# A change to a kernel

A Trainium2 kernel in Tile. Each change is traced through the code before it is run; then its result is given, and at the end why.

## The inputs

From the reference program:

~~~python
kernel_name = 'mk_adaln_d1_jaxref_r8_563a82'
_drawn_inputs = setup_inputs
def setup_inputs(seed: int=0):
    np.random.seed(seed)
    _w = jnp.asarray
    def _L0_attn_setup():
        import jax, jax.numpy as jnp
        import numpy as np
        D_HEAD = 64
        MASK_FILL = -1000000.0
        key = jax.random.key(seed)
        ks = jax.random.split(key, 5)
        batch, seq, d_model, n_heads, d_head = (4, 256, 128, 16, D_HEAD)
        bound_qkv = float(np.sqrt(6.0 / (d_model + n_heads * d_head)))
        bound_out = float(np.sqrt(6.0 / (d_head + n_heads * d_model)))
        return {'resid': jax.random.normal(ks[0], (batch, seq, d_model), dtype=jnp.float32), 'W_Q': jax.random.uniform(ks[1], (d_model, n_heads, d_head), jnp.float32, -bound_qkv, bound_qkv), 'W_K': jax.random.uniform(ks[2], (d_model, n_heads, d_head), jnp.float32, -bound_qkv, bound_qkv), 'W_V': jax.random.uniform(ks[3], (d_model, n_heads, d_head), jnp.float32, -bound_qkv, bound_qkv), 'W_out': jax.random.uniform(ks[4], (d_head, n_heads, d_model), jnp.float32, -bound_out, bound_out), 'b_out': jnp.zeros((d_model,), dtype=jnp.float32)}
    _L0_attn_in = _L0_attn_setup()
    def _L0_ffn_setup():
        import jax, jax.numpy as jnp
        import numpy as np
        from jax import lax
        D = 128
        H = 512
        E = 8
        TOPK = 2
        key = jax.random.key(seed)
        ks = jax.random.split(key, 7)
        s = 0.02
        return {'x': jax.random.normal(ks[0], (2, 256, D), dtype=jnp.float32), 'W1': jax.random.normal(ks[1], (E, D, H), dtype=jnp.float32) * s, 'b1': jnp.zeros((E, H), dtype=jnp.float32), 'W2': jax.random.normal(ks[2], (E, H, D), dtype=jnp.float32) * s, 'b2': jnp.zeros((E, D), dtype=jnp.float32), 'Wr': jax.random.normal(ks[3], (D, E), dtype=jnp.float32) * s, 'br': jnp.zeros((E,), dtype=jnp.float32)}
    _L0_ffn_in = _L0_ffn_setup()
    _L0_c = _w((lambda *s: np.random.randn(*s).astype(np.float32) * 0.05)(16, 128))
    _L0_wmod = _w((lambda *s: np.random.randn(*s).astype(np.float32) * 0.05)(128, 6 * 128) * 128 ** (-0.5))
    _d = {'L0_attn_resid': _L0_attn_in['resid'], 'L0_attn_W_Q': _L0_attn_in['W_Q'], 'L0_attn_W_K': _L0_attn_in['W_K'], 'L0_attn_W_V': _L0_attn_in['W_V'], 'L0_attn_W_out': _L0_attn_in['W_out'], 'L0_attn_b_out': _L0_attn_in['b_out'], 'L0_ffn_W1': _L0_ffn_in['W1'], 'L0_ffn_b1': _L0_ffn_in['b1'], 'L0_ffn_W2': _L0_ffn_in['W2'], 'L0_ffn_b2': _L0_ffn_in['b2'], 'L0_ffn_Wr': _L0_ffn_in['Wr'], 'L0_ffn_br': _L0_ffn_in['br'], 'L0_c': _L0_c, 'L0_wmod': _L0_wmod}
    _x0 = _d['L0_attn_resid']
    _d['L0_attn_resid'] = jax.random.normal(jax.random.fold_in(jax.random.key(seed), 1), (16, 512, 128), dtype=_x0.dtype)
    del _x0
    return _d
def setup_inputs(seed=0):
    import zlib
    import numpy as np
    out = dict(_drawn_inputs(seed))
    spreads = {'L0_attn_b_out': (0.0, 0.338),
     'L0_ffn_b1': (0.0, 0.8),
     'L0_ffn_b2': (0.0, 0.487),
     'L0_ffn_br': (0.0, 0.46)}
    factors = {'L0_attn_W_Q': 8.0,
     'L0_attn_W_K': 8.0,
     'L0_attn_W_V': 4.134,
     'L0_attn_W_out': 4.081,
     'L0_ffn_W1': 5.97,
     'L0_ffn_W2': 5.39,
     'L0_ffn_Wr': 3.655}
    for name, (base, spread) in spreads.items():
        noise = np.random.default_rng([zlib.crc32(name.encode()), seed]).standard_normal(out[name].shape)
        drawn = base * np.exp(spread * noise) if base else spread * noise
        out[name] = jnp.asarray(drawn.astype(out[name].dtype))
    for name, factor in factors.items():
        out[name] = (out[name] * factor).astype(out[name].dtype)
    return out
~~~

## The kernel

This version passes the check below. Parts that the changes do not touch are left out, as marked.

~~~python
from contextlib import ExitStack
import concourse.bass as bass
import concourse.tile as tile
from concourse import mybir
from concourse._compat import with_exitstack
from concourse.bass import ts
from concourse.masks import make_causal_mask, make_identity
FP = mybir.dt.float32
I32 = mybir.dt.int32
AF = mybir.ActivationFunctionType
ALU = mybir.AluOpType
AX = mybir.AxisListType
P = 128
# ... lines 14 to 16 left out
def kernel_body(
    ctx: ExitStack,
    tc: tile.TileContext,
    resid: bass.AP,
    w_q: bass.AP,
    w_k: bass.AP,
    w_v: bass.AP,
    w_out: bass.AP,
    b_out: bass.AP,
    w1: bass.AP,
    b1: bass.AP,
    w2: bass.AP,
    b2: bass.AP,
    w_r: bass.AP,
    b_r: bass.AP,
    c: bass.AP,
    wmod: bass.AP,
    out: bass.AP,
):
    nc = tc.nc
    B, S, D = resid.shape
    NH, DH = w_q.shape[1:]
    E, _, HID = w1.shape
    assert D == P and 2 * DH == P and S == 512 and NH == 16 and E == 8
    NT = S // P
    NP = NH // 2
    VH = 2 if NH * DH > 512 else 1
# ... lines 44 to 50 stand in the diff
    NO_ROW = 1 << 24
    def tiles_after(g, elements):
        return 2 * elements * S // TT[g] + E - 1
    NST = [tiles_after(g, len(members)) for g, members in enumerate(GROUPS)]
    FRESH = [S // n for n in TT]
    ROWW = HID + NHC * D + D + NHC
    QSCALE = 1.0 / float(DH) ** 0.5
    const = ctx.enter_context(tc.tile_pool(name="const", bufs=1))
    work = ctx.enter_context(tc.tile_pool(name="work", bufs=2))
    small = ctx.enter_context(tc.tile_pool(name="small", bufs=3))
    ring = ctx.enter_context(tc.tile_pool(name="ring", bufs=4, space=bass.MemoryType.PSUM))
    def banks(name):
        return ring.tile([P, 2, 512], FP, tag="ring", name=name)
    def bank(name):
        return banks(name)[:, 0, :]
    rt = ctx.enter_context(tc.tile_pool(name="rt", bufs=1))
    dram = ctx.enter_context(tc.tile_pool(name="dram", bufs=1, space=bass.MemoryType.DRAM))
    ET = mybir.EngineType
    in_order = tc.manual_schedule(engines={ET.PE, ET.DVE, ET.Activation, ET.SP})
    in_order.__enter__()
    class Pinned:
        last, free = None, []
        def behind(self, ins, others):
            for other in others:
                tc.add_manual_dep(
                    ins,
# ... lines 77 to 94 left out
    x_tiles = {}
# ... lines 96 to 98 left out
        x_tiles[b] = x
    load_x(0)
    wmod_sb = work.tile([P, 6, D], FP, tag="pT", name="wmod_sb")
# ... lines 102 to 109 left out
    wo_sb = const.tile([P, NP, D], FP, name="wo_sb")
# ... lines 111 to 113 left out
    bo_sb = const.tile([P, D], FP, name="bo_sb")
# ... lines 115 to 121 left out
    ident = const.tile([P, P], FP, name="ident")
# ... lines 123 to 129 left out
    nc.scalar.activation(sg, c_sb, AF.Exp, scale=-1.0)
# ... lines 131 to 133 left out
    ps = bank("ps_scT")
# ... lines 135 to 137 left out
    ps = bank("ps_mod")
    for k, j in enumerate((0, 1)):
        nc.tensor.matmul(ps[:, k * B : (k + 1) * B], wmod_sb[:, j, :], scT, start=True, stop=True)
    modT = const.tile([P, 2, B], FP, name="modT")
    nc.vector.tensor_copy(modT.rearrange("p k b -> p (k b)"), ps[:, : 2 * B])
    nc.vector.tensor_scalar_add(modT[:, 1, :], modT[:, 1, :], 1.0)
    ps = bank("ps_gate")
# ... lines 145 to 158 left out
    ps = bank("ps_ss")
# ... lines 160 to 164 left out
    def gate_rows(b, k, name):
        ps = bank(f"ps_{name}_{b}")
        nc.tensor.matmul(ps[:, :D], ident[:, b : b + 1].to_broadcast([P, P]), gate_full[:, k * D : (k + 1) * D], start=True, stop=True)
        g = small.tile([P, D], FP, tag="gate", name=f"{name}_{b}", bufs=2)
        def copy():
            nc.scalar.copy(g, ps[:, :D])
            return g
        return copy
    gates = {}
    def gate_a(b):
        copy = gate_rows(b, 0, "ga")
        evictions.append(lambda: gates.update({b: copy()}))
    ps = bank("ps_b1")
# ... lines 178 to 180 left out
    wall = dram.tile([E * P, ROWW], FP, name="wall")
# ... lines 182 to 209 left out
    after = const.tile([P, P], FP, name="after")
# ... lines 211 to 231 left out
    evictions = []
    def layernorm(b, which, half_of):
        x = x_tiles[b]
        n = f"{b}_{which}"
        if half_of == 0:
            mv = small.tile([P, NT, nc.vector.BN_AGGR_DIM], FP, tag="mv", name=f"mv_{n}", bufs=2)
            rstd = small.tile([P, NT], FP, tag="rstd", name=f"rstd_{n}", bufs=2)
            xn = work.tile([P, NT, D], FP, tag="xn", name=f"xn_{n}")
            xn_tiles[b, which] = (xn, mv, rstd)
        xn, mv, rstd = xn_tiles[b, which]
        st = small.tile([P, 2, nc.vector.BN_STATS_DIM], FP, tag="st", name=f"st_{n}_{half_of}", bufs=2)
# ... lines 243 to 247 left out
            nc.vector.tensor_scalar_add(rstd, mv[:, :, 1], EPS)
    def deviation(b, which):
        _, _, rstd = xn_tiles[b, which]
        gpsimd.tensor_tensor(rstd, rstd, half, ALU.pow)
    def normalise(b, which, half_of):
        xn, mv, rstd = xn_tiles[b, which]
        for t in range(2 * half_of, 2 * half_of + 2):
            nc.vector.tensor_scalar(
                xn[:, t, :], x_tiles[b][:, t, :], mv[:, t, 0:1], rstd[:, t : t + 1], ALU.subtract, ALU.mult
            )
    def transposed(b, hT):
        xn, _, _ = xn_tiles.pop((b, 0))
# ... lines 260 to 267 stand in the diff
        ps = bank(f"ps_row_{b}")
        nc.tensor.matmul(ps[:, : 2 * D], ident[:, b : b + 1].to_broadcast([P, P]), shift_scale, start=True, stop=True)
        row = small.tile([P, 2 * D], FP, tag="row", name=f"row_{b}", bufs=2)
        row_tiles[b] = row
        evictions.append(lambda: nc.scalar.copy(row, ps[:, : 2 * D]))
    h2 = {}
    h2_rows = {b: dram.tile([S, D], FP, name=f"h2_rows_{b}") for b in range(B)}
    x_rows = {b: dram.tile([S, D], FP, name=f"x_rows_{b}") for b in range(B)}
    def in_rows(a):
        return a.rearrange("(t p) d -> p t d", p=P)
    def kept(a):
        return a.rearrange("(p t) d -> p t d", p=P)
    offs = {}
    def offset(b):
        _, mv, rstd = xn_tiles[b, 1]
        offs[b] = small.tile([P, NT], FP, tag="off", name=f"off_{b}", bufs=2)
        nc.vector.scalar_tensor_tensor(offs[b], mv[:, :, 0], -1.0, rstd, ALU.mult, ALU.mult)
    def second_norm(b):
        x = x_tiles[b]
        xn, _, rstd = xn_tiles.pop((b, 1))
        row = row_tiles.pop(b)
        off = offs.pop(b)
        for t in range(NT):
            gpsimd.tensor_scalar(
                xn[:, t, :], x[:, t, :], rstd[:, t : t + 1], off[:, t : t + 1], ALU.mult, ALU.add
            )
        full = [P, NT, D]
# ... lines 295 to 302 stand in the diff
    zT_tiles = {}
    pT_tiles = {}
    p_tiles = {}
    def project_qk(b, n):
        ps = banks(f"ps_qk_{b}_{n}")
        nc.tensor.matmul(ps[:, 0, :], wq_sb[:, ts(n, P)], hT1[b], start=True, stop=True)
        nc.tensor.matmul(ps[:, 1, :], wk_sb[:, ts(n, P)], hT1[b], start=True, stop=True)
        qk = work.tile([P, 2, S], FP, tag="qk", name=f"qk_{b}_{n}")
        qk_tiles[b, n] = qk
        evictions.append(lambda: nc.scalar.copy(qk, ps))
    def project_v(b, vh, half_of):
        if half_of == 0:
            v_tiles[b, vh] = work.tile([P, NT, VW], FP, tag="v", name=f"v_{b}_{vh}")
        v = v_tiles[b, vh]
        ps = banks(f"ps_v_{b}_{vh}_{half_of}")
        for k in range(2):
            t = 2 * half_of + k
            nc.tensor.matmul(ps[:, k, :], hT1[b][:, ts(t, P)], wv_sb[:, ts(vh, VW)], start=True, stop=True)
        evictions.append(lambda: nc.scalar.copy(v[:, 2 * half_of : 2 * half_of + 2, :], ps))
    def evict():
        while evictions:
            evictions.pop(0)()
    def scores(b, n, tiles):
        qk = qk_tiles[b, n]
        ps = banks(f"sc_{b}_{n}_{tiles[0]}")
        width = sum((i + 1) * P for i in tiles)
        p = work.tile([P, 2, width], FP, tag=f"p_{tiles[0]}", name=f"p_{b}_{n}_{tiles[0]}")
        off = 0
# ... lines 331 to 340 left out
    def masked_max(b, n, i):
        ps, p, r = p_tiles[b, n, i]
# ... lines 343 to 346 left out
        for j in range(2):
            nc.vector.tensor_tensor_reduce(
# ... lines 349 to 351 left out
                scale=-QSCALE,
# ... lines 353 to 357 left out
    def exps(b, n, i):
        _, p, r = p_tiles[b, n, i]
        nmax, den, _ = stats[b, n, i]
# ... lines 361 to 364 left out
    def divide(b, n, i):
        _, p, r = p_tiles[b, n, i]
        _, den, rden = stats.pop((b, n, i))
        nc.vector.reciprocal(rden, den)
        for j in range(2):
            gpsimd.tensor_scalar(p[:, j, r], p[:, j, r], rden[:, j : j + 1], 1.0, ALU.mult, ALU.mult)
    def transposes(b, n, tiles):
        if tiles[0] == NT - 1:
            pT_tiles[b, n] = work.tile([P, 2, NT, S], FP, tag="pT", name=f"pT_{b}_{n}")
        pT = pT_tiles[b, n]
        ps = banks(f"ps_pT_{b}_{n}_{tiles[0]}")
        copies = []
        off = 0
        for i in tiles:
            _, p, r = p_tiles.pop((b, n, i))
            at = r.start
            for j in range(2):
                for t in range(i + 1):
                    nc.tensor.transpose(
                        ps[:, j, off + t * P : off + (t + 1) * P], p[:, j, at + t * P : at + (t + 1) * P], ident
                    )
            copies.append((i, off))
            off += (i + 1) * P
        def copy():
            for i, off in copies:
                nc.vector.tensor_copy(
                    pT[:, :, : i + 1, ts(i, P)],
# ... lines 392 to 401 stand in the diff
                    ps[j * DH : (j + 1) * DH, t * P : S],
                    v[:, t, col + j * DH : col + (j + 1) * DH],
                    pT[:, j, t, t * P : S],
                    start=(t == 0),
                    stop=(t == NT - 1),
                )
        zT = work.tile([P, S], FP, tag="zT", name=f"zT_{b}_{n}", bufs=NP + 2)
        zT_tiles[b, n] = zT
        return lambda: nc.scalar.copy(zT, ps)
    def attend(cur, prev, nxt, beside=None):
        beside = beside or {}
        def do(what):
            for task in beside.get(what, ()):
                task()
        if cur:
            scores(*cur, (3,))
            scores(*cur, (2,))
            scores(*cur, (1, 0))
            for i in (3, 2):
                masked_max(*cur, i)
                exps(*cur, i)
        if prev:
# ... lines 424 to 429 stand in the diff
                masked_max(*cur, i)
                exps(*cur, i)
            divide(*cur, 2)
        if prev:
            z_copy()
        do("a")
        if cur:
            divide(*cur, 1)
        do("b")
        if cur:
            divide(*cur, 0)
            copy = transposes(*cur, (3,))
        do("units")
        if cur:
            copy()
# ... lines 445 to 453 stand in the diff
    def project_out(b, half_of):
        ps = bank(f"ps_o_{b}_{half_of}")
        attn_out[b, half_of] = ps
        for t in range(2 * half_of, 2 * half_of + 2):
            for n in range(NP):
                nc.tensor.matmul(
                    ps[:, ts(t % 2, D)],
                    zT_tiles[b, n][:, ts(t, P)],
                    wo_sb[:, n, :],
                    start=(n == 0),
                    stop=(n == NP - 1),
                )
    def projected(b, half_of):
        if half_of == 0:
            attn_sum[b] = work.tile([P, NT, D], FP, tag="o", name=f"o_{b}", bufs=1)
        ps = attn_out.pop((b, half_of))
        nc.vector.tensor_tensor(
# ... lines 471 to 476 stand in the diff
    def attended(b, half_of):
        x = x_tiles[b][:, 2 * half_of : 2 * half_of + 2, :]
        o = attn_sum[b][:, 2 * half_of : 2 * half_of + 2, :]
        gpsimd.tensor_tensor(o, o, gates[b].unsqueeze(1).to_broadcast([P, 2, D]), ALU.mult)
        gpsimd.tensor_tensor(x, x, o, ALU.add)
    logit_banks = {}
    def logits(b):
        ps = bank(f"ps_r_{b}")
        for t in range(NT):
            nc.tensor.matmul(ps[:, ts(t, E)], hT2[b][:, ts(t, P)], wr_sb, start=True, stop=True)
        logit_banks[b] = ps
    more = const.tile([P, B * NT, E], FP, name="more")
    weight = const.tile([P, 2, B * NT], FP, name="weight")
    chosen_by = {}
    def weights(b):
        ps = logit_banks.pop(b)
        lg = small.tile([P, NT, E], FP, tag="lg", name=f"lg_{b}", bufs=2)
        top = small.tile([P, NT, 8], FP, tag="top", name=f"top_{b}", bufs=2)
        wt, sel = (small.tile([P, NT, E], FP, tag=what, name=f"{what}_{b}", bufs=2) for what in ("wt", "sel"))
        chosen_by[b] = wt, sel
        full = [P, NT, E]
        ps3 = ps[:, : NT * E].rearrange("p (t e) -> p t e", e=E)
        nc.vector.tensor_tensor(lg, ps3, br_sb.unsqueeze(1).to_broadcast(full), ALU.add)
        for t in range(NT):
            nc.vector.max(top[:, t, :], lg[:, t, :])
        nc.vector.tensor_tensor(wt, lg, top[:, :, 0:1].to_broadcast(full), ALU.subtract)
        nc.vector.tensor_tensor(sel, lg, top[:, :, 1:2].to_broadcast(full), ALU.is_ge)
        nc.scalar.activation(wt, wt, AF.Exp)
    def share(b):
        wt, sel = chosen_by[b]
# ... lines 507 to 516 left out
        ps = bank(f"ps_hT2_{b}")
# ... lines 518 to 520 left out
    def in_parts(b, **parts):
        return {name: (lambda f=f, a=a: f(b, *a)) for name, (f, *a) in parts.items()}
    def starting(b):
        return in_parts(
            b,
            ln0=(layernorm, 0, 0),
            ln1=(layernorm, 0, 1),
            dev=(deviation, 0),
            norm0=(normalise, 0, 0),
            norm1=(normalise, 0, 1),
            hT=(first_hT,),
            v0=(project_v, 0, 0),
            v1=(project_v, 0, 1),
        )
    def finishing(b):
        return in_parts(
            b,
            ga=(gate_a,),
            o0=(project_out, 0),
            o1=(project_out, 1),
            add0=(projected, 0),
            add1=(projected, 1),
            x0=(attended, 0),
            x1=(attended, 1),
            row=(modulation_rows,),
            ln0=(layernorm, 1, 0),
            ln1=(layernorm, 1, 1),
# ... lines 548 to 553 stand in the diff
            share=(share,),
        )
    class Group:
        def __init__(self, g):
            def state(name, shape):
                t = rt.tile(shape, FP, tag=f"{name}_{g}", name=f"{name}_{g}")
                nc.gpsimd.memset(t, 0.0)
                return t
            self.room = state("room", [P, E])
            self.at = state("at", [P, E])
            self.ends = state("ends", [P, 1 + len(GROUPS[g]) * E])
            self.step = state("step", [P, len(GROUPS[g]), E])
            nc.gpsimd.memset(self.step[:, :, : E - 1], 1.0)
            nc.gpsimd.memset(self.step[:, :, E - 1 :], 1.0 - E)
    groups = [Group(g) for g in range(len(GROUPS))]
# ... lines 569 to 572 left out
    rows_of = {}
    def route(b):
        g = GROUP_OF[b]
        G = groups[g]
        i = b - GROUPS[g][0]
        at = slice(b * NT, (b + 1) * NT)
        full, both = [P, NT, E], [P, 2, NT, E]
        tiles = {}
        def tmp(name, shape, dtype=FP, bufs=1):
            tiles[name] = rt.tile(shape, dtype, tag=name, name=f"{name}_{b}", bufs=bufs)
            return tiles[name]
        def choose():
            wt, sel = chosen_by[b]
# ... lines 586 to 602 left out
        def count():
            ps = tiles["ps"] = bank(f"ps_count_{b}")[:, : E * (NT + 1)]
# ... lines 605 to 608 left out
        def rank():
            pos = tmp("upto", [P, E, NT + 1])
            nc.vector.tensor_copy(pos.rearrange("p e t -> p (e t)"), tiles["ps"])
            tiles["pos"] = pos[:, :, :NT].rearrange("p e t -> p t e")
            tiles["now"] = pos[:, :, NT]
        def extend():
# ... lines 615 to 640 left out
        def place():
# ... lines 642 to 645 left out
            nc.vector.tensor_tensor(pos, pos, tiles["to_new"].unsqueeze(1).to_broadcast(full), ALU.add)
            nc.vector.tensor_tensor(pos, pos, room, ALU.add)
        def pick():
            wt, _ = chosen_by.pop(b)
            chosen = tiles["chosen"]
            part = tmp("part", both)
            pos = tiles["pos"]
            nc.vector.tensor_tensor(part, chosen, pos.unsqueeze(1).to_broadcast(both), ALU.mult)
            where = tmp("where", [P, 2, NT])
            nc.vector.tensor_reduce(where, part, AX.X, ALU.add)
            slots_of[b] = tmp("slot", [P, 2, NT], I32, bufs=2)
            nc.vector.tensor_copy(slots_of[b], where)
            nc.vector.tensor_tensor(part, chosen, wt.unsqueeze(1).to_broadcast(both), ALU.mult)
            nc.vector.tensor_reduce(weight[:, :, at], part, AX.X, ALU.add)
        def carry_on():
            new = tiles["new"]
            kept_on = tmp("kept_on", [P, E])
            nc.vector.scalar_tensor_tensor(kept_on, new, 0.0, tiles["back"], ALU.is_equal, ALU.mult)
            nc.vector.tensor_tensor(G.at, tiles["to_new"], tiles["now"], ALU.add)
            nc.vector.tensor_tensor(G.at, G.at, kept_on, ALU.add)
            nc.vector.scalar_tensor_tensor(G.room, new, float(TT[g]), tiles["lack"], ALU.mult, ALU.subtract)
        def experts():
            past = tmp(f"past_{g}", [P, len(GROUPS[g]), E])
            flat = "p i e -> p (i e)"
            nc.vector.scalar_tensor_tensor(
                past.rearrange(flat), G.ends[:, 1:], tile_of, G.step.rearrange(flat), ALU.is_le, ALU.mult
# ... lines 672 to 681 stand in the diff
        if b == GROUPS[g][-1]:
            parts["experts"] = experts
        return parts
    def scattering(b):
        g = GROUP_OF[b]
        rows = [work.tile([P, NT, D + 1], FP, tag="rows", name=f"rows_{b}_{r}") for r in range(2)]
        for r in range(2):
            nc.sync.dma_start(out=rows[r][:, :, :D], in_=kept(h2_rows[b]))
        yield
        for r in range(2):
            gpsimd.iota(
                rows[r].bitcast(I32)[:, :, D],
                pattern=[[1, NT]],
                base=((b - GROUPS[g][0]) * 2 + r) * S,
                channel_multiplier=NT,
            )
            for t in range(NT):
                ins = gpsimd.call(
                    "indirect_dma_start",
                    True,
                    out=hs[g],
                    out_offset=bass.IndirectOffsetOnAxis(ap=slots_of[b][:, r, t : t + 1], axis=0),
                    in_=rows[r][:, t, :],
                    in_offset=None,
                )
                tc.declare_no_dep(ins.ins, group=f"scatter_{g}", reason="rows of their own")
                tc.add_to_no_dep_group(f"scatter_{g}", ins.ins)
                scattered.setdefault(g, []).append(ins.ins)
                yield
    def behind_all(ins, others, reason):
        for other in others:
            tc.add_manual_dep(
                ins,
                other.name,
                mybir.DependencyInfo(mybir.DependencyClass.Sync, mybir.DependencyReason.DATA),
                reason=reason,
# ... lines 718 to 738 stand in the diff
        for j in range(2):
            if k + j < len(TILES):
                g, s = TILES[k + j]
                load = nc.sync.dma_start(
                    out=row_blocks[k][:, j, : C[g]],
                    in_=hs[g][s * TT[g] : (s + 1) * TT[g], :].rearrange("(p c) d -> p c d", c=C[g]),
                )
                if s == 0:
                    behind_all(load.ins, scattered[g], "rows of slots")
    to_rows = {}
    def slot_rows(k):
        g, _ = TILES[k]
        h = row_blocks[k // 2 * 2][:, k % 2]
        ps = bank(f"ps_hs_{k}")
        for c in range(C[g]):
            nc.tensor.transpose(ps[:, ts(c, P)], h[:, c, :D], ident)
        hT = work.tile([P, TT[g]], FP, tag="hT1", name=f"hsT_{k}")
        nc.vector.tensor_copy(hT, ps[:, : TT[g]])
        to_rows[k] = small.tile([P, C[g]], I32, tag="to_rows", name=f"to_rows_{k}", bufs=16)
        nc.vector.tensor_copy(to_rows[k], h.bitcast(I32)[:, : C[g], D])
        return hT
    def slot_hidden(k, hT):
        n = TT[TILES[k][0]]
        wts = slot_weights(k)
        hid = work.tile([P, NHC, n], FP, tag="p_3", name=f"hid_{k}")
        ps = banks(f"ps_h_{k}")
# ... lines 765 to 777 left out
        ps = bank(f"ps_e_{k}")
# ... lines 779 to 795 left out
    sent = {}
    fetched_by = []
    def slot_send(k):
        g, _ = TILES[k]
        sent[k] = []
        for c in range(C[g]):
            ins = gpsimd.call(
# ... lines 803 to 805 left out
                out_offset=bass.IndirectOffsetOnAxis(ap=to_rows[k][:, c : c + 1], axis=0),
                in_=y_blocks[k // YB][:, k % YB, c, :],
                in_offset=None,
                bounds_check=2 * len(GROUPS[g]) * S - 1,
                oob_is_err=False,
            )
            sent[k].append(ins.ins)
            tc.declare_no_dep(ins.ins, group=f"result_{g}", reason="rows of their own")
            tc.add_to_no_dep_group(f"result_{g}", ins.ins)
            for fetch_ins in fetched_by:
                tc.declare_no_dep(ins.ins, fetch_ins, reason="rows of elements that are complete")
    def slots():
        n = len(TILES)
        hT = {0: slot_rows(0)}
        hid = {}
        for k in range(n + 1):
            if k % 2 == 0 and k + 6 < n:
                slot_load(k + 6)
            if k < n:
                hid[k] = slot_hidden(k, hT.pop(k))
            if k + 1 < n:
                hT[k + 1] = slot_rows(k + 1)
            if k > 1:
# ... lines 829 to 844 stand in the diff
            ins = gpsimd.dma_start(out=got, in_=rows).ins
            for k, sends in sent.items():
                if k < tiles_after(0, i + 1):
                    behind_all(ins, sends, "rows of this element")
                else:
                    for send in sends:
# ... lines 851 to 874 stand in the diff
        m = min(3, E - e)
        if m <= 0:
            return
        wts = work.tile([P, 3, ROWW], FP, tag="pT", name=f"dense_w_{e}_{len(blocks)}")
        for j in range(m):
            nc.sync.dma_start(out=wts[:, j, :], in_=wall[(e + j) * P : (e + j + 1) * P, :])
        dense_blocks.append(wts)
    def dense_hidden(e, wts, hT):
        halves = []
        for k in range(0, NHC, 2):
            hid = work.tile([P, 2, S], FP, tag=("qk", "p_3")[k // 2], name=f"dense_hid_{e}_{k}")
            halves.append(hid)
            ps = banks(f"ps_dh_{e}_{k}")
            for j in range(2):
                nc.tensor.matmul(ps[:, j, :], wts[:, ts(k + j, P)], hT, start=True, stop=True)
            for j in range(2):
                at = ROWW - NHC + k + j
                nc.scalar.activation(hid[:, j, :], ps[:, j, :], AF.Gelu, bias=wts[:, at : at + 1])
        return halves
    def dense_out(e, wts, hid, wt, y):
        ps = bank(f"ps_de_{e}")
        for t in range(NT):
            for k in range(NHC):
                nc.tensor.matmul(
                    ps[:, ts(t, D)],
                    hid[k // 2][:, k % 2, ts(t, P)],
# ... lines 901 to 904 left out
        o = work.tile([P, NT, D], FP, tag="xn", name=f"dense_o_{e}")
# ... lines 906 to 916 left out
    def dense(b, hT, x, wt):
        gb = gate_rows(b, 1, "gb")()
# ... lines 919 to 923 left out
        for e in range(E + 1):
            if e < E:
                hid[e] = dense_hidden(e, dense_blocks[e // 3][:, e % 3, :], hT)
            if e > 0:
                dense_out(e - 1, dense_blocks[(e - 1) // 3][:, (e - 1) % 3, :], hid.pop(e - 1), wt, y)
# ... lines 929 to 932 left out
        nc.vector.tensor_tensor(y, y, gb.unsqueeze(1).to_broadcast([P, NT, D]), ALU.mult)
        nc.vector.tensor_tensor(y, y, x, ALU.add)
        nc.sync.dma_start(out=in_rows(out[b]), in_=y)
    def dense_rest(b):
        h = work.tile([P, NT, D], FP, tag="hT1", name=f"rest_h_{b}")
        nc.sync.dma_start(out=h, in_=kept(h2_rows[b]))
        x = work.tile([P, NT, D], FP, tag="x", name=f"rest_x_{b}", bufs=3)
        nc.sync.dma_start(out=x, in_=in_rows(out[b]))
        hT = work.tile([P, S], FP, tag="hT2", name=f"rest_hT_{b}", bufs=1)
        ps = bank(f"ps_rest_{b}")
        for t in range(NT):
            nc.tensor.transpose(ps[:, ts(t, P)], h[:, t, :], ident)
        nc.scalar.copy(hT, ps)
        for _ in dense(b, hT, x, more[:, b * NT : (b + 1) * NT, :]):
            pass
    routes = {}
    scatters = []
    def take(tasks, n):
        for _ in range(n):
            if next(tasks, tasks) is tasks:
                return
    for part in starting(0).values():
        part()
    project_qk(0, 0)
    evict()
    pairs = [(b, n) for b in range(B) for n in range(NP)]
    BESIDE = {
        0: dict(units="f.ga f.o0", a="r.extend", b="r.place", c="r.pick r.carry f.add0", last="rows"),
        1: dict(units="f.o1", a="s.ln0", c="f.x0 s.ln1 1 f.add1", last="f.x1 s.dev"),
        2: dict(units="v0 f.row", a="s.norm0", b="s.norm1", c="2 f.ln0"),
# ... lines 963 to 971 stand in the diff
        if n == 0 and b + 1 < B and b + 1 not in x_tiles:
# ... lines 973 to 993 stand in the diff
                    of, name = word.split(".")
# ... lines 995 to 1041 stand in the diff
    nc.vector.tensor_scalar(most, most, 0.0, None, ALU.is_gt)
    ps = bank("ps_most")
    nc.tensor.matmul(ps[:, 0:1], ones, most, start=True, stop=True)
    some = const.tile([P, 1], I32, name="some")
    nc.vector.tensor_copy(some, ps[:, 0:1])
    with tc.If(nc.values_load(some[0:1, 0:1], min_val=0, max_val=P) > 0):
        for b in range(B):
            dense_rest(b)
_INS = [
    "L0_attn_resid",
    "L0_attn_W_Q",
    "L0_attn_W_K",
    "L0_attn_W_V",
# ... lines 1055 to 1065 left out
_OUTS = [((16, 512, 128), "float32")]
def kernel(**inputs):
# ... lines 1068 to 1074 left out
    for name in _INS:
        a = _np.ascontiguousarray(inputs[name])
        arrays[f"in_{name}_dram"] = a
        args.append(nc.dram_tensor(f"in_{name}_dram", a.shape, _mybir.dt.from_np(a.dtype), kind="ExternalInput").ap())
    for i, (shape, dtype) in enumerate(_OUTS):
        dt = _mybir.dt.from_np(_np.dtype(dtype))
        args.append(nc.dram_tensor(f"out_{i}_dram", shape, dt, kind="ExternalOutput").ap())
# ... lines 1082 to 1084 left out
    got = tuple(r.results[0][f"out_{i}_dram"] for i in range(len(_OUTS)))
    return got[0]
~~~

## The check

Each version is built for the chip and then run in the instruction-level simulator with its race detector on. The run must end, and the outputs must be finite and agree with the reference within bounds. A version can fail by a data race, a semaphore race, a deadlock, NaN or inf, wrong values, a read of memory that it has not written, or a refusal by the build. The simulator fills memory that was never written with NaN and refuses most reads of bytes that still belong to an earlier tile. Tile gives a tile its slot at its first write; tiles of one tag take their slots in the order in which the code first writes them, while other ready work may be reordered; a deadlock over slots is found when the kernel is built.

## Change 1, to the kernel above

~~~diff
--- before.py
+++ after.py
@@ -44,7 +44,7 @@
     VW = NH * DH // VH
     NHC = HID // P
     LAST = B - 1
-    GROUPS = [list(range(0, B - 2)), [B - 2, B - 1]]
+    GROUPS = [list(range(0, B - 1)), [B - 1]]
     GROUP_OF = {b: g for g, members in enumerate(GROUPS) for b in members}
     TT = [256, 128]
     C = [n // P for n in TT]
@@ -260,8 +260,10 @@
         ps = bank(f"ps_hT_{b}")
         for t in range(NT):
             nc.tensor.transpose(ps[:, ts(t, P)], xn[:, t, :], ident)
-        nc.scalar.activation(
-            hT, ps, AF.Identity, bias=modT[:, 0, b : b + 1], scale=modT[:, 1, b : b + 1]
+        evictions.append(
+            lambda: nc.scalar.activation(
+                hT, ps, AF.Identity, bias=modT[:, 0, b : b + 1], scale=modT[:, 1, b : b + 1]
+            )
         )
     row_tiles = {}
     def modulation_rows(b):
@@ -295,8 +297,9 @@
         gpsimd.tensor_tensor(xn, xn, row[:, D:].unsqueeze(1).to_broadcast(full), ALU.mult)
         gpsimd.tensor_tensor(xn, xn, row[:, :D].unsqueeze(1).to_broadcast(full), ALU.add)
         h2[b] = xn
-        nc.sync.dma_start(out=kept(x_rows[b]), in_=x)
-        nc.sync.dma_start(out=kept(h2_rows[b]), in_=xn)
+    def store(b):
+        nc.sync.dma_start(out=kept(x_rows[b]), in_=x_tiles[b])
+        nc.sync.dma_start(out=kept(h2_rows[b]), in_=h2[b])
     hT1 = {}
     v_tiles = {}
     qk_tiles = {}
@@ -392,10 +395,11 @@
                     ps[:, :, off : off + (i + 1) * P].rearrange("p j (t q) -> p j t q", q=P),
                 )
         return copy
-    def z(b, n):
+    def z(b, n, ps=None):
         v, pT = v_tiles[b, n // (NP // VH)], pT_tiles.pop((b, n))
         col = n % (NP // VH) * P
-        ps = bank(f"ps_z_{b}_{n}")
+        if ps is None:
+            ps = bank(f"ps_z_{b}_{n}")
         for t in range(NT):
             for j in range(2):
                 nc.tensor.matmul(
@@ -424,6 +428,7 @@
             z_copy = z(*prev)
         if nxt:
             project_qk(*nxt)
+        do("early")
         if cur:
             divide(*cur, 3)
             for i in (1, 0):
@@ -445,9 +450,11 @@
         evict()
         do("c")
         if cur:
-            copies = transposes(*cur, (2,)), transposes(*cur, (1, 0))
-            for copy in copies:
-                copy()
+            copy_2 = transposes(*cur, (2,))
+            do("late")
+            copy_10 = transposes(*cur, (1, 0))
+            copy_2()
+            copy_10()
         do("last")
     hT2 = {}
     attn_out = {}
@@ -471,6 +478,26 @@
             attn_sum[b][:, 2 * half_of : 2 * half_of + 2, :],
             ps[:, : 2 * D].rearrange("p (t d) -> p t d", d=D),
             bo_sb.unsqueeze(1).to_broadcast([P, 2, D]),
+            ALU.add,
+        )
+    def last_out(pairs):
+        if "last" not in attn_out:
+            attn_out["last"] = banks("ps_o_last")
+        for n in pairs:
+            for t in range(NT):
+                nc.tensor.matmul(
+                    attn_out["last"][:, 0, ts(t, D)],
+                    zT_tiles[LAST, n][:, ts(t, P)],
+                    wo_sb[:, n, :],
+                    start=(n == 0),
+                    stop=(n == NP - 1),
+                )
+    def last_projected():
+        attn_sum[LAST] = work.tile([P, NT, D], FP, tag="o", name=f"o_{LAST}", bufs=1)
+        nc.vector.tensor_tensor(
+            attn_sum[LAST],
+            attn_out.pop("last")[:, 0, :].rearrange("p (t d) -> p t d", d=D),
+            bo_sb.unsqueeze(1).to_broadcast([P, NT, D]),
             ALU.add,
         )
     attn_sum = {}
@@ -548,6 +575,7 @@
             dev=(deviation, 1),
             off=(offset,),
             norm=(second_norm,),
+            store=(store,),
             hT=(second_hT,),
             lg=(logits,),
             wt=(weights,),
@@ -672,10 +700,12 @@
             )
             expert = tmp("expert", [P, 1])
             nc.vector.tensor_reduce(expert, past.rearrange(flat), AX.X, ALU.add)
-            ps = bank(f"ps_expert_{g}")
-            nc.tensor.matmul(ps[:1, : NST[g]], expert, ident[:, : NST[g]], start=True, stop=True)
+            row_of = tmp("row_of", [P, 1], I32)
+            nc.vector.tensor_scalar_mul(row_of, expert, float(P))
+            in_dram = dram.tile([NST[g], 1], I32, name=f"row_of_{g}")
+            nc.sync.dma_start(out=in_dram, in_=row_of[: NST[g]])
             rows_of[g] = rt.tile([1, NST[g]], I32, tag=f"rows_of_{g}", name=f"rows_of_{g}")
-            nc.vector.tensor_scalar_mul(rows_of[g], ps[:1, : NST[g]], float(P))
+            nc.sync.dma_start(out=rows_of[g], in_=in_dram.rearrange("s o -> o s"))
         parts = dict(
             choose=choose, count=count, rank=rank, extend=extend, place=place, pick=pick, carry=carry_on
         )
@@ -718,21 +748,24 @@
             )
     TILES = [(g, s) for g in range(len(GROUPS)) for s in range(NST[g])]
     blocks = {}
-    def weight_block(k):
-        blocks[k] = work.tile([P, 3, ROWW], FP, tag="pT", name=f"wexp_{k}")
-        for j in range(3):
-            if 3 * k + j < len(TILES):
-                g, s = TILES[3 * k + j]
-                row = nc.values_load(
-                    rows_of[g][0:1, s : s + 1],
-                    engines=(ET.SP,),
-                    min_val=0,
-                    max_val=(E - 1) * P,
-                    skip_runtime_bounds_check_because="the expert's number is clamped",
-                )
-                nc.sync.dma_start(out=blocks[k][:, j, :], in_=wall[bass.ds(row, P), :])
+    WB = 3
+    AHEAD = 2 * WB
+    def weight_load(k):
+        if k >= len(TILES):
+            return
+        if k < AHEAD and k % WB == 0:
+            blocks[k // WB] = work.tile([P, WB, ROWW], FP, tag="pT", name=f"wexp_{k // WB}")
+        g, s = TILES[k]
+        row = nc.values_load(
+            rows_of[g][0:1, s : s + 1],
+            engines=(ET.SP,),
+            min_val=0,
+            max_val=(E - 1) * P,
+            skip_runtime_bounds_check_because="the expert's number is clamped",
+        )
+        nc.sync.dma_start(out=slot_weights(k), in_=wall[bass.ds(row, P), :])
     def slot_weights(k):
-        return blocks[k // 3][:, k % 3, :]
+        return blocks[k % AHEAD // WB][:, k % WB, :]
     row_blocks = {}
     def slot_load(k):
         row_blocks[k] = work.tile([P, 2, max(C), D + 1], FP, tag=("p_2", "p_1")[k // 2 % 2], name=f"hrow_{k}")
@@ -829,16 +862,15 @@
                 slot_send(k - 2)
             if k > 0:
                 slot_out(k - 1, hid.pop(k - 1))
-            if k % 3 == 0 and 0 < k and k + 3 < n:
-                weight_block(k // 3 + 1)
+                weight_load(k - 1 + AHEAD)
             yield k
         slot_send(n - 1)
     got_tiles = {}
     def fetch(b):
         g = GROUP_OF[b]
         i = b - GROUPS[g][0]
-        x = work.tile([P, NT, D], FP, tag="zT", name=f"x2_{b}", bufs=NP + 2)
-        nc.sync.dma_start(out=x, in_=kept(x_rows[b]))
+        if g == 0:
+            fetch_x(b)
         got = work.tile([P, 2, NT, D], FP, tag="v", name=f"got_{b}")
         rows = ys[g][2 * i * S : 2 * (i + 1) * S, :].rearrange("(r p t) d -> p r t d", r=2, p=P)
         if g == 0:
@@ -851,24 +883,43 @@
                         tc.declare_no_dep(ins, send, reason="rows of elements that are not complete")
             fetched_by.append(ins)
         else:
-            ins = nc.sync.dma_start(out=got, in_=rows).ins
-            for k, sends in sent.items():
-                if TILES[k][0] == g:
-                    behind_all(ins, sends, "rows of this element")
-        got_tiles[b] = x, got
-    def combine(b):
-        x, got = got_tiles.pop(b)
-        gb = gate_rows(b, 1, "gb")()
+            for t in range(0, NT, 2):
+                ins = nc.sync.dma_start(out=got[:, :, t : t + 2, :], in_=rows[:, :, t : t + 2, :]).ins
+                for k, sends in sent.items():
+                    if TILES[k][0] == g:
+                        behind_all(ins, sends, "rows of this element")
+        got_tiles[b] = got
+    x2 = {}
+    def fetch_x(b):
+        x2[b] = work.tile([P, NT, D], FP, tag="zT", name=f"x2_{b}", bufs=NP + 2)
+        nc.sync.dma_start(out=x2[b], in_=kept(x_rows[b]))
+    def combine(b, width=NT):
+        x, got = x2.pop(b), got_tiles.pop(b)
+        gb = gates.pop((b, "gb"))
         y = work.tile([P, NT, D], FP, tag="zT", name=f"y_{b}", bufs=NP + 2)
-        for t in range(NT):
-            i = b * NT + t
-            nc.scalar.activation(y[:, t, :], got[:, 0, t, :], AF.Identity, scale=weight[:, 0, i : i + 1])
-            nc.vector.scalar_tensor_tensor(
-                y[:, t, :], got[:, 1, t, :], weight[:, 1, i : i + 1], y[:, t, :], ALU.mult, ALU.add
-            )
-        nc.vector.tensor_tensor(y, y, gb.unsqueeze(1).to_broadcast([P, NT, D]), ALU.mult)
-        (gpsimd if b == LAST - 1 else nc.vector).tensor_tensor(y, y, x, ALU.add)
-        nc.sync.dma_start(out=in_rows(out[b]), in_=y)
+        results[b] = y
+        for t in range(0, NT, width):
+            part = slice(t, t + width)
+            for u in range(t, t + width):
+                i = b * NT + u
+                nc.scalar.activation(y[:, u, :], got[:, 0, u, :], AF.Identity, scale=weight[:, 0, i : i + 1])
+            for u in range(t, t + width):
+                i = b * NT + u
+                nc.vector.scalar_tensor_tensor(
+                    y[:, u, :], got[:, 1, u, :], weight[:, 1, i : i + 1], y[:, u, :], ALU.mult, ALU.add
+                )
+            nc.vector.tensor_tensor(
+                y[:, part], y[:, part], gb.unsqueeze(1).to_broadcast([P, width, D]), ALU.mult
+            )
+            nc.vector.tensor_tensor(y[:, part], y[:, part], x[:, part], ALU.add)
+            if width < NT:
+                nc.sync.dma_start(out=in_rows(out[b])[:, part], in_=y[:, part])
+    results = {}
+    def gate_b(b):
+        copy = gate_rows(b, 1, "gb")
+        evictions.append(lambda: gates.update({(b, "gb"): copy()}))
+    def put(b):
+        nc.sync.dma_start(out=in_rows(out[b]), in_=results.pop(b))
     dense_blocks = []
     def dense_block():
         e = 3 * len(dense_blocks)
@@ -963,9 +1014,21 @@
         3: dict(units="v1", a="f.ln1", c="2", last="f.dev"),
         4: dict(units="s.hT", a="f.off", c="f.norm"),
         5: dict(units="f.hT", c="1"),
-        6: dict(units="f.lg s.v0", c="f.wt 2"),
-        7: dict(units="n.count s.v1", a="f.share", b="n.choose", c="n.rank"),
+        6: dict(units="f.lg s.v0", c="f.wt 2", last="f.store"),
+        7: dict(units="s.v1 n.count", a="f.share", b="n.choose", c="n.rank"),
     }
+    BESIDE_LAST = {
+        0: dict(units="f.ga f.o0 f.o1", a="r.extend", b="r.place",
+                c="r.pick r.carry f.add0 f.x0 f.add1 f.x1", last="rows"),
+        1: dict(units="v0 f.row", a="f.ln0", b="f.ln1", c="2", last="f.dev"),
+        2: dict(units="v1", a="f.off", c="f.norm 1", last="f.store"),
+        3: dict(units="f.hT e.ga", c="3"),
+        4: dict(units="f.lg e.row", c="f.wt 2", last="rows"),
+        5: dict(units="n.count", a="f.share", b="n.choose", c="n.rank"),
+        6: dict(a="n.extend", b="n.place", c="n.pick n.carry 3", last="n.experts"),
+        7: dict(early="o012", units="o3", late="o4", c="5", last="o56"),
+    }
+    ends = finishing(LAST)
     for at, (b, n) in enumerate(pairs):
         prev = pairs[at - 1] if at else None
         nxt = pairs[at + 1] if at + 1 < len(pairs) else None
@@ -973,21 +1036,25 @@
             load_x(b + 1)
         if (b, n) == (0, 2):
             lay_out()
-        if n == 7 and b:
+        if n == (7 if b < LAST else 5) and b:
             routes[b - 1] = route(b - 1)
         known = {
             "s": starting(b + 1) if b + 1 < B else {},
             "f": finishing(b - 1) if b else {},
             "n": routes.get(b - 1, {}),
             "r": routes.get(b - 2, {}),
+            "e": ends,
         }
         beside = {}
-        for where, words in BESIDE[n].items():
+        for where, words in (BESIDE if b < LAST else BESIDE_LAST)[n].items():
             for word in words.split():
                 if word in ("v0", "v1"):
                     tasks = [lambda b=b, k=int(word[1]): project_v(b, 1, k)]
                 elif word == "rows":
-                    tasks = [lambda b=b: scatters.append(scattering(b - 2)) or next(scatters[-1])] * (b > 1)
+                    of = b - 1 if (b, n) == (LAST, 4) else b - 2
+                    tasks = [lambda of=of: scatters.append(scattering(of)) or next(scatters[-1])] * (b > 1)
+                elif word[0] == "o":
+                    tasks = [lambda ns=word[1:]: last_out([int(n) for n in ns])]
                 elif word.isdigit():
                     tasks = [lambda k=int(word): take(scatters[-1], k)] * (b > 1)
                 else:
@@ -995,47 +1062,49 @@
                     tasks = [known[of].pop(name)] if name in known[of] else []
                 beside.setdefault(where, []).extend(tasks)
         attend((b, n), prev, nxt, beside)
-        if n == 0 and b == LAST:
-            routes[b - 2].pop("experts")()
-    weight_block(0)
-    slot_load(0)
-    slot_load(2)
-    attend(None, pairs[-1], None)
-    slot_load(4)
-    ends = finishing(LAST)
-    for name in "ga o0 o1 add0 x0 add1 x1".split():
-        ends.pop(name)()
-        evict()
+    for k in range(WB):
+        weight_load(k)
+    for k in (0, 2, 4):
+        slot_load(k)
+    z(*pairs[-1], attn_out["last"][:, 1, :])()
+    last_out([NP - 1])
+    for k in range(WB, AHEAD):
+        weight_load(k)
+    last_projected()
+    ends.pop("x0")()
+    ends.pop("x1")()
     steps = {
-        0: ["row", "ln0", "ln1"], 1: ["dev"], 2: ["off", "norm"], 4: ["hT"], 6: ["lg"], 7: ["wt"], 8: ["share"],
+        1: ["ln0", "ln1"], 2: ["dev"], 3: ["off", "norm"], 5: ["store"], 6: ["hT"], 8: ["lg"], 9: ["wt"],
+        10: ["share"],
     }
     steps = {at: [ends[name] for name in names] for at, names in steps.items()}
-    for k, part in enumerate(routes[LAST - 1].values()):
-        steps.setdefault(k, []).append(part)
     routes[LAST] = route(LAST)
     for k, part in enumerate(routes[LAST].values()):
-        steps.setdefault(9 + k, []).append(part)
+        steps.setdefault(11 + k, []).append(part)
     for at in slots():
         evict()
-        if at == 0:
-            weight_block(1)
         for part in steps.pop(at, ()):
             part()
-        if at in (6, 18):
-            scatters.append(scattering(LAST - 1 if at == 6 else LAST))
+        if at == 20:
+            scatters.append(scattering(LAST))
             next(scatters[-1])
-        if at > 6 and at != 18:
+        if at > 21:
             take(scatters[-1], 1)
         b, part = divmod(at - tiles_after(0, 1) - 4, S * 2 // TT[0])
-        if 0 <= b < len(GROUPS[0]):
+        if 0 <= b < LAST:
             if part == 0:
                 fetch(b)
+            if part == 2:
+                gate_b(b)
             if part == 3:
                 combine(b)
-    for b in GROUPS[1]:
-        fetch(b)
-    for b in GROUPS[1]:
-        combine(b)
+        if part == 0 and 0 < b <= LAST:
+            put(b - 1)
+    fetch_x(LAST)
+    gate_b(LAST)
+    evict()
+    fetch(LAST)
+    combine(LAST, 2)
     in_order.__exit__(None, None, None)
     most = small.tile([P, 1], FP, tag="rd", name="most", bufs=2)
     nc.vector.tensor_reduce(most, more.rearrange("p t e -> p (t e)"), AX.X, ALU.max)
~~~

### Trace

1. The hunks, in order.
 - GROUPS becomes 15 elements and 1.
 - `transposed` now appends its ACT write of hT to `evictions` instead of issuing it.
 - `store` is split out of `second_norm`.
 - `z` may take a given PSUM view.
 - `attend` gains the "early" and "late" places, and its copies are reordered.
 - `last_out` and `last_projected` keep one ring tile, `ps_o_last`.
 - `experts` sends row numbers through DRAM (tags `row_of`, `rows_of`).
 - `weight_load` replaces `weight_block`, with two reused pT tiles.
 - `fetch`, `combine`, `gate_b` and `put` are split.
 - BESIDE_LAST, the end of the main loop and the `slots()` schedule change.

2. GROUPS: NST[0] = 2*15*512/256 + 7 = 67 and NST[1] = 2*512/128 + 7 = 15, so there are 82 tiles. `ends` has 1 + 120 columns and `step` has 120. `row_of[: NST[g]]` takes 67 partitions, within 128, so the shapes agree.

3. Deferred hT. Does every reader of `hT1[b]` come after the write? In the steady loop `s.hT` sits in "units" of n=4. `evict()` follows in the same `attend`, and the readers `s.v0` (n=6), `s.v1` (n=7) and `project_qk(*nxt)` (n=7) come later. That case closes on the `evict()` after `do("units")`.

4. The first element does not go through `attend`. The code is `for part in starting(0).values(): part()`, then `project_qk(0, 0)`, then `evict()`. The parts run in the order ln0, ln1, dev, norm0, norm1, hT, v0, v1.
 - At hT, PE writes the four transposes into `ps_hT_0`, and the activation goes into the list: entry 0.
 - At v0, `project_v(0, 0, 0)` issues at once `nc.tensor.matmul(ps[:, k, :], hT1[b][:, ts(t, P)], wv_sb...)` for t=0 and 1. These read columns 0 to 255 of hT1[0], while entry 0 has not run.
 - v1 reads columns 256 to 511 likewise, and `project_qk(0, 0)` reads all 512 as rhs, twice.
 - Only then does `evict()` issue the ACT write.

5. Can anything run entry 0 earlier? `project_v` and `project_qk` only append. No `evict()` stands in the loop, and the loop is not in the diff. The body of `first_hT` is left out. It is unchanged, and in the passing version `transposed` wrote hT directly, so nothing printed shows a flush there.
 The matmuls therefore precede the only write of that tile in the written order, with PE kept in order by `manual_schedule`. A dependency tracker sees a later write as write-after-read, so it cannot make the matmul wait for it. hT1[0] is the first tile of its tag and holds nothing. The matmuls read memory that nobody has written.

6. r8 needs one of r4 to r7 back, and the reader of r4 is the qk copy issued in `evict()` after "units". Does ACT wait on PE behind o1 before that copy? Before it ACT has only exps and `z_copy`, which depend on earlier PE work. The qk copy frees r4, so there is no cycle.

7. Scatter counts. For of=13 on LAST: 2 (n=1), 1 (n=2), 3 (n=3), 2 (n=4) make 8. For of=14: 3 (n=6) and 5 (n=7) make 8. The rows load at n=4 follows `f.store` at n=2, and `n.pick` precedes the 3 in the same word list, so `slots_of[14]` exists when it is read.

8. `experts`: `row_of` is written by DVE as I32 from fp32 `expert`, stored by DMA, and read back as [1, NST]. `in_dram` is a pool tile, so the load carries a tracked dependence on the store. For g=0 it is built at (15,6), before `weight_load(0)`. SBUF and DRAM operands are legal for these DMAs.

9. `weight_load`: k=0 and 3 create `blocks[0]` and `blocks[1]`. `slot_weights(7)` gives block 7 % 6 // 3 = 0, column 1. Trip k=1 calls `weight_load(6)` after `slot_out(0)`, so column 0 is refilled after its readers have been written down. The last call, at k=82, returns at the length test.

10. `last_out` accumulates in one bank with n outside and t inside, and `start=(n == 0)`. For n=0, t=0..3 each start a group in the bank `[:, 0, :]`, over all 128 partitions. The Trainium skill (PSUM) states that a `first_mm` matmul clears the written bits of the whole 2 KiB bank on the quadrants it writes, leaving the data.
 After t=3 only columns 384 to 511 have bits set. At n=1, t=0 finds its bits clear and overwrites the n=0 product; t=1 and t=2 do too. From n=2 the bits are set and sums are right. Rows of t=0, 1, 2 of element 15 lose head pair 0's contribution.
 The old `project_out` had t outside, which finished each group before the next start. Is this a second fault? Yes: finite wrong values, with no error raised.

11. `z(*pairs[-1], attn_out["last"][:, 1, :])` uses the other bank of that tile, so its starts do not clear the sum's bits. Its j halves use disjoint quadrants.

12. Ranking. The fault of step 4 sits at the very start and does not depend on the schedule: the first value projection reads an unwritten hT1[0]. Step 10 is certain too, but it is reached only at the last element. The forecast is a failure by the unwritten read, with the lost partial sums behind it.

Verdict before the run: it reads memory that it has not written, or goes out of bounds (chance of passing: 3 in 100).

### Result

The version read memory that it had not written, or went out of bounds.

~~~text
RuntimeError: Attempt to read data for sbuf tensor hT1_0_253 (id: 53) accessed memory that's uninitialized
~~~

## Trying a fix

Steps 4 and 5 found it: `hT1_0_253` is the `hT1[0]` whose deferred write `project_v(0, 0, 0)` overtakes. The prologue loop must flush `evictions` after each part; the steady loop keeps its deferral. Step 10's cleared PSUM bits also need one start per bank in `last_out`.

~~~diff
--- before.py
+++ after.py
@@ -490,5 +490,5 @@
                     zT_tiles[LAST, n][:, ts(t, P)],
                     wo_sb[:, n, :],
-                    start=(n == 0),
+                    start=(n == 0 and t == 0),
                     stop=(n == NP - 1),
                 )
@@ -1005,4 +1005,5 @@
     for part in starting(0).values():
         part()
+        evict()
     project_qk(0, 0)
     evict()
~~~

With `evict()` after each prologue part, the write of `hT1[0]` precedes v0, v1 and `project_qk(0, 0)`. In `last_out`, the first matmul clears the bank, t=1 to 3 overwrite on clear bits, and later pairs add. The build already reached simulation, so slots looked sound; early eviction only returns ring tiles sooner. What remains is a hidden race or wrong value in the reworked tail, or an objection to the starts at t=1 to 3. Chance of passing: 82 in 100.

The patched version stopped with an error in the simulator.

~~~text
RuntimeError: I-16228: start=False matmul into ps_o_last_16095 outside an open accumulation group in that PSUM bank (none started, already stopped, or the data belongs to another group): missing start=True?
~~~

### A second try, on top of the first

The read of `hT1_0_253` is gone, so the first cause held; the `last_out` half of the patch fell short. The message names `ps_o_last_16095`: a `start=False` matmul there had no open group of its own. The patch left one start, at n=0 and t=0, covering columns 0 to 127, while t=1 to 3 write other columns. It also left four stops at n=7, so a bank-wide group would close at t=0. The message does not tell which of the two objected. A repair needs one start over all 512 columns and one stop after everything. A product with a zero stationary tile supplies that start and keeps the pair-by-pair order. `z` is the precedent: it starts over 0 to S, narrows, and stops on the last columns.

~~~diff
--- before.py
+++ after.py
@@ -484,4 +484,7 @@
         if "last" not in attn_out:
             attn_out["last"] = banks("ps_o_last")
+            zero = small.tile([P, D], FP, tag="gate", name="zero_last", bufs=2)
+            nc.vector.memset(zero, 0.0)
+            nc.tensor.matmul(attn_out["last"][:, 0, :], zero, zT_tiles[LAST, 0], start=True, stop=False)
         for n in pairs:
             for t in range(NT):
@@ -490,6 +493,6 @@
                     zT_tiles[LAST, n][:, ts(t, P)],
                     wo_sb[:, n, :],
-                    start=(n == 0 and t == 0),
-                    stop=(n == NP - 1),
+                    start=False,
+                    stop=(n == NP - 1 and t == NT - 1),
                 )
     def last_projected():
~~~

The zero product sets the bits of all 512 columns and leaves 0 there, so the 32 later matmuls add inside one group, closed at n=7, t=3. The zero tile takes the gate slot that `ga_14` left after element 14's `x1`, and `gb_0` comes later, so no slot cycle appears. `zT_tiles[LAST, 0]` is finite. Whatever the reworked tail still hides, a race or a wrong value after this point, is the main risk. Chance of passing: 83 in 100.

The patched version passed the check.

The run confirms the repairs together, though not on a chip. The first try had already run past the unwritten read with the flush in place. The patch cures both faults and keeps the pair-by-pair sums. "A repair needs one start over all 512 columns" is false of the chip: after one start at n=0, t=0, the other columns have clear bits and are overwritten. The likely objection is to the t=0 stop at n=7, so the zero product is probably extra work. A flush after `hT` alone would do.

## Why change 1 failed

The deciding rule comes from the order of the code: a read issued before the only write of its bytes gets no wait, because Tile sees the later write as a write after a read. Before change 1, `transposed` issued the activation at once, ahead of `v0`. A chip would be harmed too: the matmuls would take whatever SBUF held.

The second rule is for PSUM. By the Trainium skill (PSUM), a starting matmul clears the written bits of its whole bank on the quadrants it writes, and a later one without the flag overwrites where the bit is clear. Several sums on columns of their own, whose products alternate in one bank on the same quadrants, therefore take one start, on the first product. Here the simulator also wants a group still open at each `start=False`, so they likely need one stop, after the last product. The old `project_out` finished each t before the next began.

The trace in hindsight. The forecast of an unwritten read was right. Steps 4 and 5 decided it. Step 1 is loose in one place: the copies of `attend` are not reordered, since `copy_2()` and `copy_10()` still run in the old order after both `transposes` calls, and only `do("late")` is new between those calls.

Step 10 was right to expect a second fault in `last_out`, but no run reached it with the flags of change 1. The lost contribution of head pair 0 for t=0, 1 and 2 rests on the Trainium skill (PSUM). Its "with no error raised" fits the chip; the first try showed that the simulator follows accumulation groups and may stop on such flags. The step also passed over the stops.

Step 5 rested in part on the unseen body of `first_hT`; the first message settles that doubt. The pass of the patched version also covers the slot, scatter and weight reuse of steps 6, 7 and 9 in the simulator.

To carry over. When a direct write is turned into a queued closure, check every caller, the start-up sequence included, for a flush between the queueing and the first read. When sums that share a PSUM bank and its quadrants are interleaved, put the start on the first product only and, for the simulator, the stop on the last; or finish each sum before the next starts. Sums in different quadrants, as in `z`, may each have a start.
